# A change to a kernel

A Trainium2 kernel in Tile. Each change is traced through the code before it is run; then its result is given, and at the end why.

## The inputs

The reference program's inputs, by name, type and shape:

~~~text
L0_attn_x: float32 [2, 4096, 256]
L0_attn_sin: float32 [1024, 16]
L0_attn_cos: float32 [1024, 16]
L0_attn_decay: float32 [16, 2, 1]
L0_attn_Wq: float32 [256, 256]
L0_attn_Wv: float32 [256, 256]
L0_attn_Wo: float32 [256, 256]
L0_attn_Wg: float32 [256, 256]
L0_attn_ln_g: float32 [256]
L0_attn_ln_b: float32 [256]
L0_ffn_gate_W: float32 [256, 8]
L0_ffn_W1: float32 [8, 256, 512]
L0_ffn_b1: float32 [8, 512]
L0_ffn_W2: float32 [8, 512, 256]
L0_ffn_b2: float32 [8, 256]
~~~

## The kernel

This version passes the check below.

~~~python
from contextlib import ExitStack
import concourse.bass as bass
import concourse.tile as tile
from concourse import mybir
from concourse.bass import ds, ts
from concourse.masks import make_identity
from concourse._compat import with_exitstack
FP = mybir.dt.float32
I32 = mybir.dt.int32
AF = mybir.ActivationFunctionType
ALU = mybir.AluOpType
AX = mybir.AxisListType
P = 128
TB = 512
NT = TB // P
SL = 256
EPS = 1e-5
FEW = 5
LAG = 1
ENG = mybir.EngineType
IN_ORDER = {ENG.PE, ENG.DVE, ENG.Activation, ENG.SP}
SYNC = mybir.DependencyInfo(mybir.DependencyClass.Sync, mybir.DependencyReason.DATA)
GROUPS = (13, 3)
@with_exitstack
def kernel_body(
    ctx: ExitStack,
    tc: tile.TileContext,
    x: bass.AP,
    decay: bass.AP,
    wqT: bass.AP,
    wvT: bass.AP,
    wgT: bass.AP,
    woT: bass.AP,
    ln_g: bass.AP,
    ln_b: bass.AP,
    gate_w: bass.AP,
    w1: bass.AP,
    b1: bass.AP,
    w2: bass.AP,
    b2: bass.AP,
    out: bass.AP,
):
    nc = tc.nc
    B, L, D = x.shape
    H = decay.shape[0]
    E, _, F = w1.shape
    NC = D // P
    NF = F // P
    NB = B * L // TB
    BPS = L // TB
    DH = D // H
    assert sum(GROUPS) == NB
    xb = x.rearrange("b (n t p) d -> (b n) p t d", t=NT, p=P)
    ob = out.rearrange("b (n t p) d -> (b n) p t d", t=NT, p=P)
    const = ctx.enter_context(tc.tile_pool(name="const", bufs=1))
    ctx.enter_context(tc.manual_schedule(engines=IN_ORDER))
    work = ctx.enter_context(tc.tile_pool(name="work", bufs=2))
    small = ctx.enter_context(tc.tile_pool(name="small", bufs=2))
    slot = ctx.enter_context(tc.tile_pool(name="slot", bufs=2))
    ROW = D + 8
    KEPT = NC * F + D + NF + 1
    dram = ctx.enter_context(tc.tile_pool(name="dram", bufs=1, space=bass.MemoryType.DRAM))
    ps_a = ctx.enter_context(tc.tile_pool(name="ps_a", bufs=3, space=bass.MemoryType.PSUM))
    ps_y = ctx.enter_context(tc.tile_pool(name="ps_y", bufs=2, space=bass.MemoryType.PSUM))
    ps_s = ctx.enter_context(tc.tile_pool(name="ps_s", bufs=3, space=bass.MemoryType.PSUM))
    lam_col = const.tile([P, NC], FP, tag="lam_col", name="lam_col")
    x_tiles = {}
    def load_x(i):
        t = work.tile([P, NT, D], FP, tag="x", name=f"x_{i}", bufs=3)
        nc.sync.dma_start(out=t, in_=xb[i])
        x_tiles[i] = t
    def load_square(name, w):
        t = const.tile([P, NC, D], FP, tag=name, name=name)
        nc.scalar.dma_start(out=t, in_=w.rearrange("(c p) o -> p c o", p=P))
        return t
    load_x(0)
    lam_row = const.tile([1, H], FP, tag="lam_row", name="lam_row")
    nc.scalar.dma_start(out=lam_row, in_=decay[:, 1, :].rearrange("h x -> x h"))
    wv_sb = load_square("wv_sb", wvT)
    wg_sb = load_square("wg_sb", wgT)
    wq_sb = load_square("wq_sb", wqT)
    lng_sb = const.tile([P, NC], FP, tag="lng", name="lng_sb")
    nc.scalar.dma_start(out=lng_sb, in_=ln_g)
    lnb_sb = const.tile([P, NC], FP, tag="lnb", name="lnb_sb")
    nc.scalar.dma_start(out=lnb_sb, in_=ln_b)
    wo_sb = load_square("wo_sb", woT)
    gw_sb = const.tile([P, NC, E], FP, tag="gw", name="gw_sb")
    nc.scalar.dma_start(out=gw_sb, in_=gate_w.rearrange("(c p) e -> p c e", p=P))
    ident = const.tile([P, P], FP, tag="ident", name="ident")
    make_identity(nc, ident)
    ones = const.tile([P, P], FP, tag="ones", name="ones")
    nc.vector.memset(ones, 1.0)
    tri = const.tile([P, P], FP, tag="tri", name="tri")
    nc.gpsimd.affine_select(
        out=tri, in_=ones, compare_op=ALU.is_gt, fill=0.0, base=0,
        pattern=[[1, P]], channel_multiplier=-1,
    )
    half_neg = const.tile([P, NT, 1], FP, tag="half_neg", name="half_neg")
    nc.vector.memset(half_neg, -0.5)
    rank_sb = const.tile([P, NT, E], FP, tag="rank", name="rank_sb")
    for e in range(E):
        nc.vector.memset(rank_sb[:, :, e : e + 1], float(E - e))
    load_x(1)
    load_x(2)
    kept = const.tile([P, E, KEPT], FP, tag="kept", name="kept")
    w2_sb = const.tile([P, E, NF, D], FP, tag="w2_sb", name="w2_sb")
    for e in range(E):
        nc.vector.memset(kept[:, e, KEPT - 1 :], float(E - e))
    def keep(e, after):
        dma = nc.sync.dma_start(
            out=w2_sb[:, e, :, :], in_=w2[e].rearrange("(c p) d -> p c d", p=P)
        )
        if after is not None:
            tc.add_manual_dep(dma.ins, after, SYNC, reason="not all at once")
        at = 0
        for src, n in (
            (w1[e].rearrange("(c p) f -> p c f", p=P), NC),
            (b2[e : e + 1].partition_broadcast(P), 1),
            (b1[:, ts(e, NF)].unsqueeze(1), 1),
        ):
            size = n * src.shape[-1]
            nc.sync.dma_start(
                out=kept[:, e, at : at + size].rearrange("p (c f) -> p c f", c=n), in_=src
            )
            at += size
    nc.vector.tensor_scalar_mul(lng_sb, lng_sb, 0.5)
    nc.vector.tensor_scalar_mul(lnb_sb, lnb_sb, 0.5)
    MAXS = 21
    m_tab = const.tile([1, MAXS, E], FP, tag="m_tab", name="m_tab")
    nc.gpsimd.iota(m_tab, [[1, MAXS], [0, E]], base=0, channel_multiplier=0,
                   allow_small_or_imprecise_dtypes=True)
    e_tab = const.tile([1, MAXS, E], FP, tag="e_tab", name="e_tab")
    nc.gpsimd.iota(e_tab, [[0, MAXS], [1, E]], base=0, channel_multiplier=0,
                   allow_small_or_imprecise_dtypes=True)
    m_rows = const.tile([1, 4, E], FP, tag="m_rows", name="m_rows")
    nc.vector.tensor_scalar_mul(m_rows, m_tab[:, :4, :], float(SL))
    NONE = 2 * TB * max(GROUPS)
    zeros = const.tile([P, 1, D], FP, tag="zeros", name="zeros")
    nc.gpsimd.memset(zeros, 0.0)
    none = const.tile([P, 2 * E - 1, ROW - D], FP, tag="none", name="none")
    nc.gpsimd.iota(none, [[P, 2 * E - 1], [0, ROW - D]], base=NONE, channel_multiplier=1,
                   allow_small_or_imprecise_dtypes=True)
    nc.gpsimd.memset(none[:, :, 1:2], 0.0)
    def put_none(rows, k, n):
        rows = rows.rearrange("(n p) d -> p n d", p=P)
        return (
            nc.gpsimd.dma_start(out=rows[:, :, :D], in_=zeros.broadcast_to([P, n, D])),
            nc.gpsimd.dma_start(out=rows[:, :, D:], in_=none[:, k : k + n, :]),
        )
    no_rows = dram.tile([E * P, ROW], FP, tag="no_rows", name="no_rows")
    put_none(no_rows, 0, E)
    number = const.tile([P, NT, ROW - D], FP, tag="number", name="number")
    nc.gpsimd.iota(number, [[2 * P, NT], [0, ROW - D]], base=0, channel_multiplier=2,
                   allow_small_or_imprecise_dtypes=True)
    class Group:
        def __init__(self, k, n_blocks):
            self.k, self.n_blocks = k, n_blocks
            self.full = max(0, 4 * n_blocks - 7)
            self.rest = 8 * n_blocks + 7 - 2 * self.full
            assert self.rest <= MAXS
            self.cap = n_blocks * TB + P
            self.dump = E * self.cap
            rows = self.dump + (E - 1) * P
            self.xs = dram.tile([rows, ROW], FP, tag=f"xs_{k}", name=f"xs_{k}")
            self.ys = dram.tile(
                [NONE + (2 * E - 1) * P, D], FP, tag=f"ys_{k}", name=f"ys_{k}"
            )
            self.first = const.tile([P, E], FP, tag=f"first_{k}", name=f"first_{k}")
            nc.gpsimd.iota(self.first, [[self.cap, E]], base=0, channel_multiplier=0,
                           allow_small_or_imprecise_dtypes=True)
            self.base = self.first
            self.taken = const.tile([1, E], FP, tag=f"taken_{k}", name=f"taken_{k}")
            nc.vector.memset(self.taken, 0.0)
            self.filled = []
            self.stored = []
            self.dumps = const.tile([1, MAXS, 1], FP, tag=f"dumps_{k}", name=f"dumps_{k}")
            nc.vector.tensor_scalar(
                self.dumps, m_tab[:, :, 0:1], float(E - 1 - self.rest), 0.0, ALU.add, ALU.max
            )
            nc.vector.tensor_scalar(
                self.dumps, self.dumps, float(P), float(self.dump), ALU.mult, ALU.add
            )
            self.off = const.tile([1, MAXS, E], FP, tag=f"off_{k}", name=f"off_{k}")
            nc.vector.scalar_tensor_tensor(
                self.off, m_tab, float(P), self.dumps.broadcast_to([1, MAXS, E]),
                ALU.mult, ALU.subtract,
            )
        def put(self, dma):
            key = f"xs_{self.k}"
            tc.declare_no_dep(dma.ins, group=key, reason="rows of their own")
            tc.add_to_no_dep_group(key, dma.ins)
            self.filled.append(dma.ins.name)
        def put_none(self, row, e):
            self.put(nc.gpsimd.dma_start(out=self.xs[ds(row, P), :], in_=no_rows[ts(e, P), :]))
        def get(self, dma, writers):
            tc.add_to_no_dep_group(f"xs_{self.k}", dma.ins)
            for name in writers:
                tc.add_manual_dep(dma.ins, name, SYNC, reason="rows written before")
        def store(self, dma):
            key = f"ys_{self.k}"
            tc.declare_no_dep(dma.ins, group=key, reason="rows of their own")
            tc.add_to_no_dep_group(key, dma.ins)
            self.stored.append(dma.ins.name)
    groups = [Group(k, n) for k, n in enumerate(GROUPS)]
    for gr in groups:
        for dma in put_none(gr.xs[gr.dump :, :], E, E - 1):
            gr.put(dma)
    place = {}
    for gr in groups:
        for j in range(gr.n_blocks):
            place[len(place)] = (gr, j)
    def rstd_of(var, name):
        n = var.shape[1]
        r = small.tile([P, n, 1], FP, tag="rstd", name=f"rstd_{name}", bufs=4)
        nc.vector.tensor_scalar_add(r, var, EPS)
        nc.gpsimd.tensor_tensor(r, r, half_neg[:, :n, :], ALU.pow)
        return r
    def row_stats(src, name):
        mv = small.tile([P, NT, 2], FP, tag="mv", name=f"mv_{name}")
        for t in range(NT):
            st = small.tile([P, 6], FP, tag="bnst", name=f"bnst_{name}_{t}", bufs=4)
            nc.vector.bn_stats(st, src(t))
            nc.vector.bn_aggr(mv[:, t, :], st)
        return mv
    def normalise(dst, src, mv, r, name):
        less = small.tile([P, 2, 1], FP, tag="less2", name=f"less_{name}")
        nc.vector.scalar_tensor_tensor(
            less, mv[:, 2:, 0:1], -1.0, r[:, 2:, :], ALU.mult, ALU.mult
        )
        for t in range(2):
            nc.vector.tensor_scalar(
                dst[:, t, :], src(t), mv[:, t, 0:1], r[:, t, :], ALU.subtract, ALU.mult
            )
        for t in range(2, NT):
            nc.scalar.activation(
                dst[:, t, :], src(t), AF.Identity, bias=less[:, t - 2, :], scale=r[:, t, :]
            )
    def columns_of(src, dst, name):
        for c in range(NC):
            pt = ps_a.tile([P, TB], FP, tag="pa", name=f"pt_{name}_{c}")
            for t in range(NT):
                nc.tensor.transpose(pt[:, ts(t, P)], src[:, t, ts(c, P)], ident)
            nc.scalar.copy(dst[:, c, :], pt)
    def project(w, xT, o, name):
        ps = ps_a.tile([P, TB], FP, tag="pa", name=name)
        for c in range(NC):
            last = nc.tensor.matmul(
                ps, w[:, c, ts(o, P)], xT[:, c, :], start=(c == 0), stop=(c == NC - 1)
            )
        projected[0] = last.ins.name
        return ps
    projected = [None]
    states = {}
    x1s = {}
    slots = []
    def attention(i):
        x_t = x_tiles.pop(i)
        xT = work.tile([P, NC, TB], FP, tag="xT", name=f"xT_{i}")
        columns_of(x_t, xT, f"x_{i}")
        yield
        state = work.tile([P, NC, TB], FP, tag="state", name=f"state_{i}")
        for o in range(NC):
            v_ps = project(wv_sb, xT, o, f"v_{i}_{o}")
            first = i % BPS == 0
            nc.vector.tensor_tensor_scan(
                state[:, o, :],
                lam_col[:, o : o + 1].broadcast_to([P, TB]),
                v_ps,
                0.0 if first else states[i - 1][:, o, TB - 1 : TB],
                ALU.mult,
                ALU.add,
            )
        states[i] = state
        yield
        gate = work.tile([P, NC, TB], FP, tag="gate", name=f"gate_{i}")
        for o in range(NC):
            g_ps = project(wg_sb, xT, o, f"g_{i}_{o}")
            nc.scalar.activation(gate[:, o, :], g_ps, AF.Tanh, scale=0.5)
            nc.vector.scalar_tensor_tensor(
                gate[:, o, :], gate[:, o, :], 1.0, g_ps, ALU.add, ALU.mult
            )
        yield
        y = work.tile([P, NC, TB], FP, tag="y", name=f"y_{i}", bufs=1)
        for o in range(NC):
            q_ps = project(wq_sb, xT, o, f"q_{i}_{o}")
            nc.vector.tensor_tensor(y[:, o, :], q_ps, state[:, o, :], ALU.mult)
        yield
        yn = work.tile([P, NT, D], FP, tag="y", name=f"yn_{i}", bufs=1)
        yt = []
        for t2 in range(NT // 2):
            pt = ps_y.tile([P, 2, D], FP, tag="py", name=f"yt_{i}_{t2}")
            for u in range(2):
                for c in range(NC):
                    nc.tensor.transpose(
                        pt[:, u, ts(c, P)], y[:, c, ts(2 * t2 + u, P)], ident
                    )
            yt.append(pt)
        mv = row_stats(lambda t: yt[t // 2][:, t % 2, :], f"y{i}")
        r = rstd_of(mv[:, :, 1:2], f"y{i}")
        yield
        normalise(yn, lambda t: yt[t // 2][:, t % 2, :], mv, r, f"y{i}")
        yield
        yg = work.tile([P, NC, TB], FP, tag="yg", name=f"yg_{i}", bufs=1)
        for c in range(NC):
            pt = ps_a.tile([P, TB], FP, tag="pa", name=f"yc_{i}_{c}")
            for t in range(NT):
                nc.tensor.transpose(pt[:, ts(t, P)], yn[:, t, ts(c, P)], ident)
            nc.scalar.activation(
                yg[:, c, :], pt, AF.Identity,
                bias=lnb_sb[:, c : c + 1], scale=lng_sb[:, c : c + 1],
            )
            nc.vector.tensor_tensor(yg[:, c, :], yg[:, c, :], gate[:, c, :], ALU.mult)
        yield
        rr = work.tile([P, NT, ROW], FP, tag="x1", name=f"x1_{i}", bufs=3)
        nc.vector.tensor_scalar_add(rr[:, :, D:], number, float(2 * TB * place[i][1]))
        for t2 in range(NT // 2):
            o_ps = ps_a.tile([P, 2, D], FP, tag="pa", name=f"ao_{i}_{t2}")
            for u in range(2):
                for c in range(NC):
                    nc.tensor.matmul(
                        o_ps[:, u, :], yg[:, c, ts(2 * t2 + u, P)], wo_sb[:, c, :],
                        start=(c == 0), stop=(c == NC - 1),
                    )
            nc.vector.tensor_tensor(
                rr[:, 2 * t2 : 2 * t2 + 2, :D], o_ps, x_t[:, 2 * t2 : 2 * t2 + 2, :], ALU.add
            )
        x1 = rr
        mv = row_stats(lambda t: rr[:, t, :D], f"a{i}")
        r = rstd_of(mv[:, :, 1:2], f"a{i}")
        yield
        normalise(x1[:, :, :D], lambda t: rr[:, t, :D], mv, r, f"a{i}")
        x1s[i] = x1
        yield
        x1T = work.tile([P, NC, TB], FP, tag="x1T", name=f"x1T_{i}", bufs=1)
        columns_of(x1, x1T, f"x1_{i}")
        yield
        lg_ps = ps_a.tile([P, NT, E], FP, tag="pa", name=f"lg_{i}")
        for t in range(NT):
            for c in range(NC):
                nc.tensor.matmul(
                    lg_ps[:, t, :], x1T[:, c, ts(t, P)], gw_sb[:, c, :],
                    start=(c == 0), stop=(c == NC - 1),
                )
        def stat(name):
            return small.tile([P, NT, 1], FP, tag=name, name=f"{name}_{i}")
        def row(name):
            return small.tile([P, NT, E], FP, tag=name, name=f"{name}_{i}")
        def wide(s):
            return s.broadcast_to([P, NT, E])
        m = stat("m")
        nc.vector.tensor_reduce(m, lg_ps, AX.X, ALU.max)
        g = row("g")
        nc.vector.tensor_tensor(g, lg_ps, wide(m), ALU.subtract)
        nc.scalar.activation(g, g, AF.Exp)
        den = stat("den")
        nc.vector.tensor_reduce(den, g, AX.X, ALU.add)
        nc.vector.reciprocal(den, den)
        nc.vector.tensor_tensor(g, g, wide(den), ALU.mult)
        def largest(src, name, hot):
            top = stat(f"top{name}")
            nc.vector.tensor_reduce(top, src, AX.X, ALU.max)
            eq = row(f"eq{name}")
            nc.vector.tensor_tensor(eq, src, wide(top), ALU.is_equal)
            nc.vector.tensor_tensor(eq, eq, rank_sb, ALU.mult)
            best = stat(f"best{name}")
            nc.vector.tensor_reduce(best, eq, AX.X, ALU.max)
            nc.vector.tensor_tensor(hot, eq, wide(best), ALU.is_equal)
            return top, best
        hot = small.tile([P, 2, NT, E], FP, tag="hot", name=f"hot_{i}")
        top1, first = largest(g, "1", hot[:, 0])
        nc.vector.tensor_copy(x1[:, :, D + 1 : D + 2], first)
        rest = row("rest")
        nc.vector.scalar_tensor_tensor(rest, hot[:, 0], -2.0, g, ALU.mult, ALU.add)
        top2, _ = largest(rest, "2", hot[:, 1])
        tot = stat("tot")
        nc.vector.tensor_tensor(tot, top1, top2, ALU.add)
        nc.vector.tensor_scalar_add(tot, tot, 1e-8)
        nc.vector.reciprocal(tot, tot)
        second = x1[:, :, D + 3 : D + 4]
        nc.vector.tensor_tensor(second, top2, tot, ALU.mult)
        nc.vector.tensor_tensor(top1, top1, tot, ALU.mult)
        nc.vector.tensor_tensor(x1[:, :, D + 2 : D + 3], top1, second, ALU.subtract)
        gr, j = place[i]
        taken = row("took")
        nc.vector.tensor_tensor(taken, hot[:, 0], hot[:, 1], ALU.add)
        upto = small.tile([P, NT + 1, E], FP, tag="upto", name=f"upto_{i}")
        nc.vector.memset(upto[:, 0, :], 0.0)
        for t in range(NT):
            nc.vector.tensor_tensor(upto[:, t + 1, :], upto[:, t, :], taken[:, t, :], ALU.add)
        yield
        n_ps = ps_a.tile([P, NT + 1, E], FP, tag="pa", name=f"n_{i}")
        nc.tensor.matmul(n_ps, ones, upto, start=True, stop=False)
        nc.tensor.matmul(n_ps[:, :NT, :], tri, taken, start=False, stop=True)
        at = row("at")
        nc.vector.tensor_tensor(
            at, n_ps[:, :NT, :], gr.base.unsqueeze(1).broadcast_to([P, NT, E]), ALU.add
        )
        base = small.tile([P, E], FP, tag=f"base", name=f"base_{i}")
        nc.vector.tensor_tensor(base, n_ps[:, NT, :], gr.base, ALU.add)
        gr.base = base
        nc.vector.tensor_tensor(
            hot, hot, at.unsqueeze(1).broadcast_to([P, 2, NT, E]), ALU.mult
        )
        pos = small.tile([P, 2, NT, 1], I32, tag="pos", name=f"pos_{i}", bufs=3)
        with nc.allow_low_precision(reason="row numbers are whole and below 2 ** 24"):
            for k in range(2):
                nc.vector.tensor_reduce(pos[:, k], hot[:, k], AX.X, ALU.add)
        for t in range(NT):
            for k in range(2):
                gr.put(nc.gpsimd.indirect_dma_start(
                    out=gr.xs,
                    out_offset=bass.IndirectOffsetOnAxis(ap=pos[:, k, t, :], axis=0),
                    in_=x1s[i][:, t, :],
                    in_offset=None,
                ))
        schedule(gr, j)
        yield
    def schedule(gr, j):
        n = max(0, 4 * (j + 1) - 7) - max(0, 4 * j - 7)
        plan_slots(gr, f"{gr.k}_{j}", n, False)
        if j == gr.n_blocks - 1:
            ends = small.tile([1, E], I32, tag="s_ends", name=f"ends_{gr.k}")
            nc.vector.tensor_copy(ends, gr.base[:1, :])
            for e in range(E):
                row = nc.values_load(
                    ends[:, e : e + 1], engines=[ENG.Pool],
                    min_val=e * gr.cap, max_val=(e + 1) * gr.cap - P,
                )
                gr.put_none(row, e)
            plan_slots(gr, f"{gr.k}_rest", gr.rest, True)
    def plan_slots(gr, name, n, rest):
        if n == 0:
            return
        size = P if rest else SL
        def vec(tag, dtype=FP):
            return small.tile([1, E], dtype, tag=f"s_{tag}", name=f"{tag}_{name}")
        def tab(tag):
            return small.tile([1, MAXS, E], FP, tag=f"s_{tag}", name=f"{tag}_{name}")[:, :n, :]
        def wide(v):
            return v.unsqueeze(1).broadcast_to([1, n, E])
        rows = vec("rows", I32)
        nc.vector.scalar_tensor_tensor(
            rows, gr.base[:1, :], float(size - 1 if rest else 0), gr.first[:1, :],
            ALU.add, ALU.subtract,
        )
        full = vec("full", I32)
        nc.vector.tensor_single_scalar(
            full, rows, size.bit_length() - 1, ALU.logical_shift_right
        )
        if rest:
            nc.vector.tensor_scalar_mul(gr.taken, gr.taken, float(SL // P))
        free = vec("free")
        nc.vector.tensor_tensor(free, full, gr.taken, ALU.subtract)
        upto = vec("upto")
        nc.vector.tensor_tensor_scan(upto, ones[:1, :E], free, 0.0, ALU.mult, ALU.add)
        below = vec("below")
        nc.vector.tensor_tensor(below, upto, free, ALU.subtract)
        got = tab("got")
        nc.vector.tensor_tensor(got, wide(below), m_tab[:, :n, :], ALU.is_le)
        past = tab("past")
        nc.vector.tensor_tensor(past, wide(upto), m_tab[:, :n, :], ALU.is_le)
        nc.vector.tensor_tensor(got, got, past, ALU.subtract)
        row = vec("row")
        nc.vector.tensor_tensor(row, gr.taken, below, ALU.subtract)
        nc.vector.scalar_tensor_tensor(
            row, row, float(size), gr.first[:1, :], ALU.mult, ALU.add
        )
        if not rest:
            took = vec("take")
            nc.vector.tensor_reduce(took, got.rearrange("x m e -> x e m"), AX.X, ALU.add)
            nc.vector.tensor_tensor(gr.taken, gr.taken, took, ALU.add)
        off = gr.off if rest else m_rows
        nc.vector.tensor_tensor(past, wide(row), off[:, :n, :], ALU.add)
        nc.vector.tensor_tensor(past, past, got, ALU.mult)
        at = small.tile([1, MAXS, 1], FP, tag="s_at", name=f"at_{name}")[:, :n, :]
        nc.vector.tensor_reduce(at, past, AX.X, ALU.add)
        plan = small.tile([1, 2, MAXS, 1], I32, tag="s_plan", name=f"plan_{name}", bufs=5)
        if rest:
            nc.vector.tensor_tensor(plan[:, 0, :n, :], at, gr.dumps[:, :n, :], ALU.add)
        else:
            nc.vector.tensor_copy(plan[:, 0, :n, :], at)
        nc.vector.tensor_tensor(got, got, e_tab[:, :n, :], ALU.mult)
        with nc.allow_low_precision(reason="expert numbers"):
            nc.vector.tensor_reduce(plan[:, 1, :n, :], got, AX.X, ALU.add)
        for m in range(n):
            slots.append((gr, f"{name}_{m}", plan, m, size, gr.filled))
        gr.filled = []
    def load_slot(s):
        gr, name, plan, m, size, writers = s
        row = nc.values_load(
            plan[0:1, 0, m, :], engines=[ENG.SP],
            min_val=0, max_val=gr.dump + (E - 1) * P - size,
        )
        xg = slot.tile([P, SL // P, ROW], FP, tag="xg", name=f"xg_{name}", bufs=4)
        xg = xg[:, : size // P, :]
        gr.get(
            nc.sync.dma_start(
                out=xg, in_=gr.xs[ds(row, size), :].rearrange("(p t) d -> p t d", p=P),
            ),
            writers,
        )
        return gr, name, plan, m, size, xg
    def slot_columns(s):
        gr, name, plan, m, size, xg = s
        xgT = slot.tile([P, NC, SL], FP, tag="xgT", name=f"xgT_{name}")[:, :, :size]
        pt = ps_s.tile([P, NC, SL], FP, tag="ps", name=f"xt_{name}")[:, :, :size]
        for c in range(NC):
            for t in range(size // P):
                nc.tensor.transpose(pt[:, c, ts(t, P)], xg[:, t, ts(c, P)], ident)
        nc.vector.tensor_copy(xgT, pt)
        e = nc.values_load(
            plan[0:1, 1, m, :], engines=[ENG.Activation], min_val=0, max_val=E - 1
        )
        w1_t = slot.tile([P, 1, NC * F], FP, tag="w1", name=f"w1_{name}")
        nc.scalar.copy(w1_t, kept[:, ds(e, 1), : NC * F])
        wb = slot.tile([P, 1, KEPT - NC * F], FP, tag="wb", name=f"wb_{name}", bufs=3)
        nc.scalar.copy(wb, kept[:, ds(e, 1), NC * F :])
        w1_t = w1_t[:, 0, :].rearrange("p (c f) -> p c f", c=NC)
        return gr, name, plan, m, size, xg, xgT, w1_t, wb[:, 0, :]
    def slot_first(s):
        gr, name, plan, m, size, xg, xgT, w1_t, wb = s
        b1_t = wb[:, D : D + NF]
        hT = slot.tile([P, NF, SL], FP, tag="hT", name=f"hT_{name}")[:, :, :size]
        per = TB // size
        for f0 in range(0, NF, per):
            ph = ps_s.tile([P, per, size], FP, tag="ps", name=f"ph_{name}_{f0}")
            for u in range(per):
                for c in range(NC):
                    nc.tensor.matmul(
                        ph[:, u, :], w1_t[:, c, ts(f0 + u, P)], xgT[:, c, :],
                        start=(c == 0), stop=(c == NC - 1),
                    )
            for u in range(per):
                f = f0 + u
                nc.scalar.activation(
                    hT[:, f, :], ph[:, u, :], AF.Relu, bias=b1_t[:, f : f + 1]
                )
        return gr, name, plan, m, size, xg, hT, wb
    def slot_second(s):
        gr, name, plan, m, size, xg, hT, wb = s
        n_t = size // P
        b2_t = wb[:, :D].unsqueeze(1)
        e = nc.values_load(plan[0:1, 1, m, :], engines=[ENG.PE], min_val=0, max_val=E - 1)
        y = slot.tile([P, SL // P, D], FP, tag="ysl", name=f"ysl_{name}", bufs=4)[:, :n_t, :]
        po = ps_s.tile([P, SL // P, D], FP, tag="ps", name=f"po_{name}")[:, :n_t, :]
        for t in range(n_t):
            for f in range(NF):
                nc.tensor.matmul(
                    po[:, t, :], hT[:, f, ts(t, P)], w2_sb[:, ds(e, 1), f, :],
                    start=(f == 0), stop=(f == NF - 1),
                )
        first = slot.tile([P, SL // P, 1], FP, tag="first", name=f"first_{name}")[:, :n_t, :]
        nc.vector.tensor_tensor(
            first, xg[:, :, D + 1 : D + 2],
            wb[:, D + NF :].unsqueeze(1).broadcast_to([P, n_t, 1]), ALU.is_equal,
        )
        to = slot.tile([P, SL // P, 1], I32, tag="to", name=f"to_{name}", bufs=4)[:, :n_t, :]
        nc.vector.tensor_tensor(to, first, xg[:, :, D : D + 1], ALU.add)
        nc.vector.tensor_tensor(first, first, xg[:, :, D + 2 : D + 3], ALU.mult)
        nc.vector.tensor_tensor(first, first, xg[:, :, D + 3 : D + 4], ALU.add)
        nc.vector.tensor_tensor(y, po, b2_t.broadcast_to([P, n_t, D]), ALU.add)
        for t in range(n_t):
            nc.vector.scalar_tensor_tensor(
                y[:, t, :], y[:, t, :], first[:, t, :], xg[:, t, :D], ALU.mult, ALU.add
            )
        return gr, size, to, y
    def store_slot(s):
        gr, size, to, y = s
        for t in range(size // P):
            gr.store(nc.gpsimd.indirect_dma_start(
                out=gr.ys,
                out_offset=bass.IndirectOffsetOnAxis(ap=to[:, t, :], axis=0),
                in_=y[:, t, :],
                in_offset=None,
            ))
        left[gr.k] -= size // P
        if left[gr.k] == 0:
            to_load.extend((i, h) for i in place if place[i][0] is gr for h in range(HT))
    HT = NT // 2
    def load_sum(i, h):
        gr, j = place[i]
        y2 = work.tile([P, HT, 2, D], FP, tag="y2", name=f"y2_{i}_{h}", bufs=3)
        dma = nc.sync.dma_start(
            out=y2,
            in_=gr.ys[ts(2 * j + h, TB), :].rearrange("(t p k) d -> p t k d", t=HT, p=P),
        )
        for name in gr.stored:
            tc.add_manual_dep(dma.ins, name, SYNC, reason="rows stored before")
        to_weigh.extend((i, h, t, y2) for t in range(HT))
    def weigh(i, h, t, y2):
        if t == 0:
            stats[i, h] = small.tile([P, HT, 2], FP, tag="mvf", name=f"mvf_{i}_{h}")
        z = y2[:, t, 0, :]
        nc.vector.tensor_tensor(z, z, y2[:, t, 1, :], ALU.add)
        st = small.tile([P, 6], FP, tag="bnst", name=f"bnst_f{i}_{h}_{t}", bufs=4)
        nc.vector.bn_stats(st, z)
        nc.vector.bn_aggr(stats[i, h][:, t, :], st)
        if t == HT - 1:
            to_scale.append((i, h, y2))
    def scale_of(i, h, y2):
        r = rstd_of(stats[i, h][:, :, 1:2], f"f{i}_{h}")
        to_end.append((i, h, y2, r))
    def end(i, h, y2, r):
        less = small.tile([P, HT, 1], FP, tag="less", name=f"less_{i}_{h}")
        nc.vector.scalar_tensor_tensor(
            less, stats[i, h][:, :, 0:1], -1.0, r, ALU.mult, ALU.mult
        )
        for t in range(HT):
            z = y2[:, t, 0, :]
            nc.scalar.activation(z, z, AF.Identity, bias=less[:, t, :], scale=r[:, t, :])
        nc.scalar.dma_start(out=ob[i][:, ts(h, HT), :], in_=y2[:, :, 0, :])
    loaded, turned, hidden, out_of = [], [], [], []
    to_load, to_weigh, to_scale, to_end = [], [], [], []
    stats = {}
    left = {gr.k: 2 * gr.full + gr.rest for gr in groups}
    turn = [0]
    debt = [0.0]
    def load_ahead():
        while slots and len(loaded) + len(turned) < 3:
            loaded.append(load_slot(slots.pop(0)))
    def turn_ahead():
        if loaded and not turned:
            turned.append(slot_columns(loaded.pop(0)))
    def combining():
        return to_load or to_weigh or to_scale or to_end
    def some_combining(n):
        for _ in range(n):
            if to_end:
                end(*to_end.pop(0))
            if to_scale:
                scale_of(*to_scale.pop(0))
            if to_load and len(to_weigh) <= HT:
                load_sum(*to_load.pop(0))
            elif to_weigh:
                weigh(*to_weigh.pop(0))
    def half():
        turn[0] ^= 1
        done, size = 0, P
        if turn[0] or not hidden:
            load_ahead()
            turn_ahead()
            if turned:
                size = done = turned[0][4]
                hidden.append(slot_first(turned.pop(0)))
        if not done and (len(hidden) == 2 or (hidden and not turned and not slots)):
            size = done = hidden[0][4]
            out_of.append(slot_second(hidden.pop(0)))
        elif out_of:
            store_slot(out_of.pop(0))
        load_ahead()
        turn_ahead()
        todo = 3 * len(to_load) + len(to_weigh)
        debt[0] += todo * size / (P * max(1, 2 * sum(left.values()) - 8))
        some_combining(int(debt[0]))
        debt[0] -= int(debt[0])
        return done
    steps = {i: attention(i) for i in range(NB)}
    next(steps[0])
    lam_ch = const.tile([1, H, DH], FP, tag="lam_ch", name="lam_ch")
    nc.vector.tensor_copy(lam_ch, lam_row.unsqueeze(2).broadcast_to([1, H, DH]))
    lam_flat = lam_ch.rearrange("x h d -> x (h d)")
    lam_ps = ps_a.tile([P, TB], FP, tag="pa", name="lam_ps")
    for c in range(NC):
        nc.tensor.transpose(lam_ps[:, c : c + 1], lam_flat[:, ts(c, P)], ident[:1, :1])
    nc.vector.tensor_copy(lam_col, lam_ps[:, :NC])
    to_keep = list(range(E))
    for i in range(NB + 2):
        now = sum(s[4] for s in slots + loaded) + sum(s[4] for s in turned)
        now = 2 * min(5 * SL, now - SL * LAG * (i > FEW))
        def fill(n):
            nonlocal now
            if to_keep:
                keep(to_keep.pop(0), projected[0])
            load_ahead()
            for _ in range(n):
                done = 0
                while now > 0 and done < SL:
                    size = half() or SL
                    done += size
                    now -= size
        older, old, new, after = (
            steps[j] if 0 <= j < NB else iter(()) for j in (i - 2, i - 1, i, i + 1)
        )
        next(old, None)
        next(new, None)
        next(older, None)
        next(old, None)
        fill(1 if i > FEW else 0)
        next(new, None)
        next(old, None)
        next(older, None)
        fill(1)
        next(new, None)
        fill(1)
        next(old, None)
        if 0 < i < NB - 2:
            load_x(i + 2)
        next(after, None)
        fill(1)
        next(old, None)
        fill(1)
        next(older, None)
        fill(10)
    while half() or out_of:
        pass
    while combining():
        some_combining(1)
def kernel(**inputs):
    import numpy as _np
    import concourse.bacc as _bacc
    import concourse.tile as _tile
    from concourse import mybir as _mybir
    from concourse.bass_utils import run_bass_kernel_spmd as _run
    a = {name[3:]: _np.asarray(v) for name, v in inputs.items()}
    def columns(v):
        return v.reshape(-1, P).T
    laid = {
        "x": a["attn_x"],
        "decay": a["attn_decay"],
        "wqT": a["attn_Wq"].T,
        "wvT": a["attn_Wv"].T,
        "wgT": a["attn_Wg"].T,
        "woT": a["attn_Wo"].T,
        "ln_g": columns(a["attn_ln_g"]),
        "ln_b": columns(a["attn_ln_b"]),
        "gate_w": a["ffn_gate_W"],
        "w1": a["ffn_W1"],
        "b1": columns(a["ffn_b1"]),
        "w2": a["ffn_W2"],
        "b2": a["ffn_b2"],
    }
    nc = _bacc.Bacc("TRN2", target_bir_lowering=False, num_devices=1)
    arrays, args = {}, []
    for name, v in laid.items():
        v = _np.ascontiguousarray(v)
        arrays[f"in_{name}_dram"] = v
        args.append(nc.dram_tensor(f"in_{name}_dram", v.shape, _mybir.dt.from_np(v.dtype), kind="ExternalInput").ap())
    args.append(nc.dram_tensor("out_0_dram", laid["x"].shape, _mybir.dt.float32, kind="ExternalOutput").ap())
    with _tile.TileContext(nc) as tc:
        kernel_body(tc, *args)
    r = _run(nc, [arrays], core_ids=[0])
    return r.results[0]["out_0_dram"]
~~~

## The check

Each version is built for the chip and then run in the instruction-level simulator with its race detector on. The run must end, and the outputs must be finite and agree with the reference within bounds. A version can fail by a data race, a semaphore race, a deadlock, NaN or inf, wrong values, a read of memory that it has not written, or a refusal by the build. The simulator fills memory that was never written with NaN and refuses most reads of bytes that still belong to an earlier tile. Tile gives a tile its slot at its first write; tiles of one tag take their slots in the order in which the code first writes them, while other ready work may be reordered; a deadlock over slots is found when the kernel is built.

## Change 1, to the kernel above

~~~diff
--- before.py
+++ after.py
@@ -549,19 +549,21 @@
                     po[:, t, :], hT[:, f, ts(t, P)], w2_sb[:, ds(e, 1), f, :],
                     start=(f == 0), stop=(f == NF - 1),
                 )
-        first = slot.tile([P, SL // P, 1], FP, tag="first", name=f"first_{name}")[:, :n_t, :]
-        nc.vector.tensor_tensor(
-            first, xg[:, :, D + 1 : D + 2],
-            wb[:, D + NF :].unsqueeze(1).broadcast_to([P, n_t, 1]), ALU.is_equal,
-        )
+        weight = slot.tile([P, SL // P, 1], FP, tag="weight", name=f"weight_{name}")[:, :n_t, :]
         to = slot.tile([P, SL // P, 1], I32, tag="to", name=f"to_{name}", bufs=4)[:, :n_t, :]
-        nc.vector.tensor_tensor(to, first, xg[:, :, D : D + 1], ALU.add)
-        nc.vector.tensor_tensor(first, first, xg[:, :, D + 2 : D + 3], ALU.mult)
-        nc.vector.tensor_tensor(first, first, xg[:, :, D + 3 : D + 4], ALU.add)
+        mine = wb[:, D + NF :]
+        nc.vector.scalar_tensor_tensor(
+            to, xg[:, :, D + 1 : D + 2], mine, xg[:, :, D : D + 1], ALU.is_equal, ALU.add
+        )
+        nc.vector.scalar_tensor_tensor(
+            weight, xg[:, :, D + 1 : D + 2], mine, xg[:, :, D + 2 : D + 3],
+            ALU.is_equal, ALU.mult,
+        )
+        nc.vector.tensor_tensor(weight, weight, xg[:, :, D + 3 : D + 4], ALU.add)
         nc.vector.tensor_tensor(y, po, b2_t.broadcast_to([P, n_t, D]), ALU.add)
         for t in range(n_t):
             nc.vector.scalar_tensor_tensor(
-                y[:, t, :], y[:, t, :], first[:, t, :], xg[:, t, :D], ALU.mult, ALU.add
+                y[:, t, :], y[:, t, :], weight[:, t, :], xg[:, t, :D], ALU.mult, ALU.add
             )
         return gr, size, to, y
     def store_slot(s):
@@ -624,15 +626,15 @@
     def combining():
         return to_load or to_weigh or to_scale or to_end
     def some_combining(n):
+        while to_end:
+            end(*to_end.pop(0))
         for _ in range(n):
-            if to_end:
-                end(*to_end.pop(0))
-            if to_scale:
-                scale_of(*to_scale.pop(0))
             if to_load and len(to_weigh) <= HT:
                 load_sum(*to_load.pop(0))
             elif to_weigh:
                 weigh(*to_weigh.pop(0))
+        while to_scale:
+            scale_of(*to_scale.pop(0))
     def half():
         turn[0] ^= 1
         done, size = 0, P
~~~

### Trace

1. The diff, hunk by hunk.
 - Hunk 1, `slot_second`: tag `first` becomes tag `weight` ([P, SL // P, 1], FP, default two buffers). `to` (I32, four buffers) and `weight` are now made by `scalar_tensor_tensor` with the pointer scalar `mine = wb[:, D + NF :]`.
 - Hunk 1, last line: the scale of `y` reads `weight[:, t, :]`.
 - Hunk 2, `some_combining`: `end` runs for all of `to_end` before the loop. The loop keeps only load or weigh. `scale_of` runs for all of `to_scale` after the loop. Tags touched by order: `y2` (3 buffers), `mvf` (2), `rstd` (4), `less` (2), `bnst` (4).

2. Shape of `mine`. `wb` has width KEPT − NC·F = D + NF + 1, and `slot_columns` hands on `wb[:, 0, :]`. So `wb[:, D + NF :]` is [P, 1], one FP value per partition. Its bytes are the last column of `kept`, set by `nc.vector.memset(kept[:, e, KEPT - 1 :], float(E - e))` and copied by `nc.scalar.copy(wb, ...)` before the slot is used. The operand is written under that name before it is read.

3. Arithmetic of the new instructions. `to` = (xg[D+1] is_equal mine) + xg[D], which is what `first` plus xg[D] gave. `weight` = (equal) × xg[D+2], then + xg[D+3], again the old formula. Can an I32 output from FP inputs be refused here? The kernel writes I32 by `scalar_tensor_tensor` in `plan_slots` (`rows`), and the instruction here only adds elementwise, without accumulation. The operands are all in SBUF, start at partition 0 and share a quadrant, so the VectorE quadrant hang does not arise. The values are whole and below 2^24.

4. Slots of `weight`. Two buffers; the first write and the last read are both on DVE within one `slot_second`. Slot k+2 is written after slot k's last read in program order, so the ring cannot stall. `to` keeps its four buffers and its Pool reader. Hunk 1 closes.

5. Hunk 2: does the drain still end? `while combining(): some_combining(1)` empties `to_end` first, then loads or weighs one item, then scales. Each call makes progress as emission. The Python loop ends.

6. What does one tile's life look like? `weigh` with t == 0 makes `stats[i, h]` (tag `mvf`, pool `small`, bufs=2), and its first write is `nc.vector.bn_aggr(stats[i, h][:, t, :], st)`. Its readers are `scale_of` (`stats[i, h][:, :, 1:2]`, a DVE add in `rstd_of`) and `end` (`stats[i, h][:, :, 0:1]`, the DVE instruction writing `less`). So the third `mvf` can take its slot only after `end` of the first one has run. DVE is in `IN_ORDER`, so it runs in emission order.

7. Old order, for n large, with tiles numbered k. From empty: L0, L1, w0a, w0b, then [scale 0] L2, [end 0] w1a, w1b, [scale 1] L3, [end 1] w2a. Loads come while `len(to_weigh) <= HT` with HT = 2. `end 0` stands ahead of w2a, so `mvf_2` found `mvf_0` read out. The old interleaving was what kept two buffers enough.

8. New order within one call. The loop emits L0, L1, w0a, w0b, L2, w1a, w1b, L3, w2a, and only after the loop comes any `scale_of`; `end` comes in the next call. From w0b to w2a is six trips: w0b, L2, w1a, w1b, L3, w2a. So a call whose n covers that stretch puts w2a ahead of `scale 0` and `end 0` on DVE. The question is whether n ever reaches nine from empty, or six from w0b.

9. n during the draining of group 1. Group 0: n_blocks 13, full = 45, rest = 104 + 7 − 90 = 21, left = 111. Group 1: n_blocks 3, full = 5, rest = 24 + 7 − 10 = 21, left = 31. When group 0 reaches zero, `to_load` gains 13 × 2 = 26 entries. With group 1 untouched, todo = 78 and the divisor is 2·31 − 8 = 54: 1.44 items per half of size P, 2.89 per half of size SL. As `left` falls, todo falls with it, so a typical n is 1 to 3. Those calls do not by themselves cover six trips, and `end` runs at the head of the next call.

10. n at the last store. The last slot of group 1 is stored in `half` by `store_slot(out_of.pop(0))`, in the branch where `done` stays 0 and `size` stays P. `left[1]` becomes 0, so `to_load` gains 3 × 2 = 6 entries in the same call. Then `todo = 3 * len(to_load) + len(to_weigh)` is at least 18, and the divisor is `P * max(1, 2 * 0 - 8)` = P. `debt` grows by at least 18 × 128 / 128 = 18, so `some_combining(18)` or more is called. Six loads plus twelve weighs are exactly 18 items: all of group 1 goes through one loop.

11. Following that call. If nothing of group 0 remains, `to_end` is drained at its head. Trips: L0, L1, w0a, w0b, L2, w1a, w1b, L3, w2a. w0a takes one `mvf` slot, w1a the other, and w2a needs the slot of `mvf_0`. `mvf_0` still has readers to come: the add of `scale_of(0)`, emitted after trip 18, and the `less` of `end(0)`, emitted in the next `some_combining`. Both are DVE instructions behind w2a's `bn_aggr`, on an engine kept in written order. DVE waits on itself. Any leftover items of group 0 only lengthen the loop and do not shorten the run of weighs.

12. `y2` in the same call. L3 is the fourth tile of a three-buffer tag and waits for `end(0)`'s output DMA, and w3a on DVE waits for L3. That is a second cycle through the same missing `end`, met after w2a.

13. Weighing. Hunk 1 is equivalent and legal. Hunk 2 moves the readers of `mvf` behind the third writer whenever one call holds enough trips, and the last store of group 1 makes n at least 18 from fixed numbers, on every schedule. The cycle is over slots, so the build should meet it before any value is computed. The forecast is a deadlock.

Verdict before the run: it deadlocks (chance of passing: 4 in 100).

### Result

The version deadlocked.

~~~text
DeadlockException: Deadlock detected!
Tile y2_14_1_12113 (needed by I-12114, InstDMACopy from kernel.py::585) is waiting for a slot of tag 'y2' of pool 'work' (bufs=3); all of that tag's slots are held by y2_13_0_12089, y2_13_1_12091, y2_14_0_12102.
Tile mvf_14_0_12115 (needed by I-12119, InstBNStatsAggregate from kernel.py::599) is waiting for a slot of tag 'mvf' of pool 'small' (bufs=2); all of that tag's slots are held by mvf_13_0_12093, mvf_13_1_12104.
If the tiles on a line above must be live at the same time, raise bufs= for their tag or give some of them another tag.
  line 741, in kernel: with _tile.TileContext(nc) as tc:
~~~

## Trying a fix

Steps 10 to 12 found this. The message's mvf_14_0 is step 11's third tile, blocked by mvf_13_0 and mvf_13_1; y2_14_1 is step 12's fourth load, blocked by y2_13_0, y2_13_1 and y2_14_0. Both can be met by scaling and ending between trips, so the repair tried here goes in the loop.

~~~diff
--- before.py
+++ after.py
@@ -630,10 +630,12 @@
             end(*to_end.pop(0))
         for _ in range(n):
+            while to_end:
+                end(*to_end.pop(0))
             if to_load and len(to_weigh) <= HT:
                 load_sum(*to_load.pop(0))
             elif to_weigh:
                 weigh(*to_weigh.pop(0))
-        while to_scale:
-            scale_of(*to_scale.pop(0))
+            while to_scale:
+                scale_of(*to_scale.pop(0))
     def half():
         turn[0] ^= 1
~~~

Each trip now ends what is ready, loads or weighs, then scales. Thus `end` of tile 0 precedes L2, and `end` of tile 1 precedes L3 and w2a, so two `mvf` and three `y2` slots suffice. The drain at the head of a call stays, so an `rstd` tile waits no longer across calls than before. The remaining risk is a fault in hunk 1's fused instructions, which the build's stop may have hidden; it looks small. Chance of passing: 92 in 100.

The patched version passed the check.

The pass confirms that ending and scaling inside each trip lets both waits be met; hunk 1 was not tested alone, and the patched version was not run on a chip. The patch cures the fault and keeps the drain at the head of a call. It gives up scaling once after the loop.

## Why change 1 failed

The deciding rule is that a tile takes its slot at its first write, once the last use of an earlier tile has freed it, while DVE, in `IN_ORDER`, keeps the written order. It comes from the check's text and the code. Before the change `scale_of` and `end` ran inside each trip, so `end` of tile 0 came before w1a and before L3.

On a chip. The build stops while the instructions are being ordered, so no program exists and nothing reaches a chip.

The trace in hindsight. The forecast was right, by the true cause. Step 10 decided it, with n of at least 18 at the last store, and step 11 traced it to `mvf`.

The `y2` wait of L3 is emitted at trip 8, before w2a at trip 9, and the message lists both as blocked. It closes into a cycle only at w3a, which stands behind w2a on DVE and ahead of `end` of tile 0, as step 12 has it. A call that stopped after L3 would leave `end` of tile 0 free to run at the head of the next call.

The recounts hold: 45 and 21 give left = 111, 5 and 21 give 31, 78 / 54 = 1.44, and 6 loads plus 12 weighs = 18. The message points to earlier calls having got through, since only blocks 13 and 14 appear.

To carry over. When a change moves the last readers of a rotating tile out of a per-item loop, find the largest trip count one call can get, here at the last store, where `to_load` gains six entries while the divisor is down to 1, and compare the tiles first written in that call with each tag's bufs. A tile beyond the bufs is a deadlock where the moved readers stand, on an engine kept in written order, behind its first write or behind work that waits for it.
